# A change to a kernel

A Trainium2 kernel in raw Bass. Each change is traced through the code before it is run; then its result is given, and at the end why.

## The inputs

From the reference program:

~~~python
kernel_name = 'mk_prb_d1_jaxref_r8_83dc16'
~~~

The reference program's inputs, by name, type and shape:

~~~text
L0_attn_hidden_states: float32 [4, 1024, 256]
L0_attn_w_q: float32 [256, 256]
L0_attn_w_k: float32 [256, 256]
L0_attn_w_v: float32 [256, 256]
L0_attn_w_o: float32 [256, 256]
L0_attn_eg_w1: float32 [64, 256]
L0_attn_eg_b1: float32 [64]
L0_attn_eg_w2: float32 [1, 64]
L0_attn_eg_b2: float32 [1]
L0_attn_memory_gate: float32 [16]
L0_attn_fine_memories: float32 [4, 16, 16, 16]
L0_attn_fine_memory_norms: float32 [4, 16, 16]
L0_ffn_gate_weight: float32 [8, 256]
L0_ffn_w_gate: float32 [8, 176, 256]
L0_ffn_w_up: float32 [8, 176, 256]
L0_ffn_w_down: float32 [8, 256, 176]
L0_ffn_sw_gate: float32 [352, 256]
L0_ffn_sw_up: float32 [352, 256]
L0_ffn_sw_down: float32 [256, 352]
~~~

## The kernel

This version passes the check below. Parts that the changes do not touch are left out, as marked.

~~~python
import numpy as np
import concourse.bass as bass
from concourse import mybir
from contextlib import ExitStack
F32 = mybir.dt.float32
F32R = mybir.dt.float32r
BF16 = mybir.dt.bfloat16
I32 = mybir.dt.int32
ALU = mybir.AluOpType
ACT = mybir.ActivationFunctionType
AX = mybir.AxisListType
P = 128
B, SEQ, H = 4, 1024, 256
T = B * SEQ
NTA = T // P
NT = SEQ // P
NS = 2
ST = SEQ // NS
TS = ST // P
KC = H // P
NH, HD, NM = 16, 16, 4
HH = NH // KC
HE = HD + 1
VC = 32
E, F, FS = 8, 176, 352
TOP = 2
FC = F // 2
G1 = H // 4
EPS = 1e-6
LN_EPS = 1e-5
NP = NH // 2
PP = NP // KC
MV = NM * (HD + 1) + HE
CF = NM * 2 * HD
CC = CF + 2 * HD
WN = CC + 2 * (NM + 1)
BP = 512 // WN
NB3 = -(-NP // BP)
SF = (P, P, FS - 2 * P)
SF_ORDER = (2, 0, 1)
NBLK = TOP * T // P + E - 1
UNROLL = 4
SLOTS = -(-(NBLK + 1) // UNROLL) * UNROLL
NI = SLOTS + 8
WUP = KC * E * 2 * F
WQKV = KC * 3 * H
W_PIECE, Q_PIECE = WUP // B, WQKV // B
D_PIECE = E * 2 * H // B
def places(nc, scope):
    def sb(name, shape, dt=F32):
        return scope.enter_context(nc.sbuf_tensor(name, shape, dt))
    def bank(name):
        return scope.enter_context(nc.psum_tensor(name, [P, 512], F32))
    def sem(name):
        return scope.enter_context(nc.semaphore(name))
    return sb, bank, sem
def three(pe, out, a, b, start, stop):
    pe.matmul(out, a[0], b[0], start=start, stop=False)
    pe.matmul(out, a[0], b[1], start=False, stop=False)
    return pe.matmul(out, a[1], b[0], start=False, stop=stop)
def chain(eng, done, before=0):
    links = [0]
    def link(ins):
        links[0] += 1
        ins.then_inc(done, 1)
        eng.wait_ge(done, before + links[0])
    return link, links
TOKEN_LINKS = 15
def tokens_phase(nc, d, c, w):
    with ExitStack() as scope:
        sb, bank, sem = places(nc, scope)
# ... lines 72 to 102 left out
        old = {"x": x_in[1][:, :, :].rearrange("p t n -> p (t n)"), "w": stage_w[:, :]}
        def carve(buffer, n, m=None):
            size = n * (m or 1)
            part = old[buffer][:, taken[buffer]:taken[buffer] + size]
            taken[buffer] += size
            return part if m is None else part.rearrange("p (n m) -> p n m", m=m)
# ... lines 109 to 137 left out
        s_wh, s_wl, s_dve, s_pool = sem("t_wh"), sem("t_wl"), sem("t_dve"), sem("t_pool")
        POOL_LINKS = 3
        NB = NS * len(SF)
# ... lines 141 to 163 left out
            def tokens(u, index):
                sp.dma_start(x_in[u][:, :, :], x_tok[bass.ds(index, 1), :, :, :]
                             .rearrange("b p t c -> p (b t) c")).then_inc(s_x[u], 16)
# ... lines 167 to 202 left out
        def _(pe):
# ... lines 204 to 207 left out
            with pe.Fori(0, B // 2) as it:
                for u in range(2):
# ... lines 210 to 243 left out
                    def logits(s):
                        pe.wait_ge(s_silu, b * NB + s * len(SF) + 1)
                        pe.wait_ge(s_xl, b * NS * KC + KC + s + 1)
                        if s:
                            pe.wait_ge(s_lg, b * NS + s)
                        for j in range(TS):
                            mm = pe.matmul(ps_a[s][:, j * E:(j + 1) * E],
                                           logitT[SF[2]:SF[2] + E, j * P:(j + 1) * P],
                                           c["ident"][SF[2]:SF[2] + E, SF[2]:SF[2] + E],
                                           start=True, stop=True)
                        mm.then_inc(s_lgT, 1)
                    def down(s):
                        pe.wait_ge(s_hl, b * NB + (s + 1) * len(SF))
                        for j in range(TS):
                            if j % 2 == 0:
                                pe.wait_ge(s_base, b * 2 * NS + 2 * s + j // 2 - 1)
                            for f in range(len(SF)):
                                mm = three(pe, ps_y[j // 2][:, (j % 2) * H:(j % 2 + 1) * H],
                                           [hT[i][0:SF[f], f, j * P:(j + 1) * P] for i in range(2)],
                                           [sd[i][0:SF[f], f, :] for i in range(2)],
                                           f == 0, f == len(SF) - 1)
                            if j % 2:
                                mm.then_inc(s_y, 1)
# ... lines 267 to 280 left out
                    for i in range(NT):
                        mm = pe.matmul(ps_g[0][:, (i + 1) * E:(NT + 1) * E], ones_bf[:, :],
                                       mask[:, i, :].unsqueeze(1).broadcast_to([P, NT - i, E]),
                                       start=False, stop=(i == NT - 1))
                    mm.then_inc(s_pre, 1)
# ... lines 286 to 294 left out
            def normed(b, u, stored):
                act.wait_ge(s_rstd, b + 1)
                act.wait_ge(s_xst[u], stored)
                for t in range(NT):
                    act.activation(xn[u][:, t, :], x_in[u][:, t, :], ACT.Identity,
                                   bias=shift[:, t:t + 1], scale=rstd[:, t:t + 1]).then_inc(s_xn, 1)
# ... lines 301 to 310 left out
                    def silu_of(k):
                        s, f = k // len(SF), SF_ORDER[k % len(SF)]
                        act.wait_ge(s_g, b * NB + k + 1)
                        act.wait_ge(s_gu, b * NB + k - 1)
                        ins = act.activation(silu[0:SF[f], k % 2, :], ps_g[k % 2][0:SF[f], :], ACT.Silu)
                        if f == 2:
                            act.wait_ge(s_lgT, b * NS + s)
                            ins = act.activation(logitT[SF[2]:SF[2] + E, :],
                                                 ps_g[k % 2][SF[2]:SF[2] + E, :], ACT.Copy)
                        ins.then_inc(s_silu, 1)
                    def high(k):
                        s, f = k // len(SF), SF_ORDER[k % len(SF)]
                        act.wait_ge(s_gu, b * NB + k + 1)
                        act.wait_ge(s_y, b * 2 * NS + 2 * s)
                        act.activation(hT[0][0:SF[f], f, :], hf[0:SF[f], k % 2, :], ACT.Copy).then_inc(s_hh, 1)
                    def logits_out(s):
                        act.wait_ge(s_lgT, b * NS + s + 1)
                        act.wait_ge(s_slot, b)
                        act.activation(logit[:, s * TS:(s + 1) * TS, :],
                                       ps_a[s][:, 0:TS * E].rearrange("p (t e) -> p t e", e=E),
                                       ACT.Copy).then_inc(s_lg, 1)
# ... lines 332 to 353 left out
        def _(dve):
# ... lines 355 to 361 left out
            def norm_stats(b, u, loaded):
                dve.wait_ge(s_x[u], loaded)
                dve.wait_ge(s_xn, b * NT)
                for t in range(NT):
                    ins = dve.bn_stats(stats[:, t, :], x_in[u][:, t, :])
                ins.then_inc(s_st, 1)
                dve.wait_ge(s_st, b + 1)
                dve.memset(tick[:, :], 0.0)
                for t in range(NT):
                    ins = dve.bn_aggr(meanvar[:, t, :], stats[:, t, :])
                ins.then_inc(s_mv, 1)
            norm_stats(2, 0, 32)
            dve.wait_ge(c["s_load"], c["n_load"] * 16)
            dve.tensor_copy(before_bf[:, :], c["before"][:, :]).then_inc(s_pro, 1)
# ... lines 376 to 378 left out
            with dve.Fori(0, B // 2) as it:
                for u in range(2):
                    b = it * 2 + (2 + u)
                    link, links = chain(dve, s_dve, b * TOKEN_LINKS)
                    for s in range(NS):
                        for kc in range(KC):
# ... lines 385 to 388 left out
                    def rows_of(k):
                        f = SF_ORDER[k % len(SF)]
                        dve.wait_ge(s_silu, b * NB + k + 1)
                        dve.wait_ge(s_u, b * NB + k + 1)
                        dve.wait_ge(s_hl, b * NB + k - 1)
                        dve.tensor_tensor(hf[0:SF[f], k % 2, :], ps_u[k % 2][0:SF[f], :],
                                          silu[0:SF[f], k % 2, :], ALU.mult).then_inc(s_gu, 1)
                    def low(k):
                        f = SF_ORDER[k % len(SF)]
                        dve.wait_ge(s_hh, b * NB + k + 1)
                        dve.tensor_tensor(hT[1][0:SF[f], f, :], hf[0:SF[f], k % 2, :],
                                          hT[0][0:SF[f], f, :].bitcast(F32), ALU.subtract).then_inc(s_hl, 1)
                    def residual(s):
                        for j in range(2):
                            dve.wait_ge(s_y, b * 2 * NS + 2 * s + j + 1)
                            dve.wait_ge(s_bst[s], b * 16)
                            t = s * TS + 2 * j
                            dve.tensor_tensor(base_sb[:, s, 2 * j:2 * j + 2, :],
                                              ps_y[j][:, :].rearrange("p (t n) -> p t n", n=H),
                                              x_in[u][:, t:t + 2, :], ALU.add).then_inc(s_base, 1)
# ... lines 409 to 424 left out
                    def over_experts(x):
                        return x.unsqueeze(2).broadcast_to([P, NT, E])
                    by_rank = c["rank_e"][:, :].unsqueeze(1).broadcast_to([P, NT, E])
                    dve.wait_ge(s_lg, b * NS + NS)
                    link(dve.tensor_reduce(r_m[:, 0, :], logit[:, :, :], AX.X, ALU.max))
# ... lines 430 to 450 left out
                    link(dve.tensor_tensor(pos[:, :, :], ps_g[0][:, 0:NT * E]
                                           .rearrange("p (t e) -> p t e", e=E),
                                           c["run"][:, :].unsqueeze(1).broadcast_to([P, NT, E]), ALU.add))
                    dve.tensor_tensor(c["run"][:, :], ps_g[0][:, NT * E:(NT + 1) * E], c["run"][:, :],
                                      ALU.add).then_inc(s_pos, 1)
                    link(dve.tensor_tensor(pos[:, :, :], pos[:, :, :],
                                           c["region"][:, :].unsqueeze(1).broadcast_to([P, NT, E]), ALU.add))
                    dve.tensor_tensor(r_b[:, :, :], r_s[:, 0, :, :], pos[:, :, :], ALU.mult)
                    link(dve.tensor_tensor(r_c[:, :, :], r_s[:, 1, :, :], pos[:, :, :], ALU.mult))
# ... lines 460 to 473 left out
            def per_block(x):
                return x.unsqueeze(1).broadcast_to([P, NI, E])
            link(dve.tensor_scalar(count_f[:, :], c["run"][:, :], float(P - 1), None, ALU.add))
            link(dve.tensor_copy(count_i[:, :], count_f[:, :]))
            link(dve.tensor_scalar(count_i[:, :], count_i[:, :], 7, None, ALU.logical_shift_right))
            link(dve.tensor_copy(count_f[:, :], count_i[:, :]))
            link(dve.memset(first[:, 0:1], 0.0))
            for e in range(E):
                link(dve.tensor_tensor(first[:, e + 1:e + 2], first[:, e:e + 1], count_f[:, e:e + 1], ALU.add))
            link(dve.tensor_scalar(last1[:, :], first[:, E:E + 1], -1.0, None, ALU.add))
            link(dve.tensor_scalar(blk[:, :], c["blk_row"][:, :], last1[:, 0:1], None, ALU.min))
            link(dve.tensor_tensor(ge[:, :, :], blk[:, :].unsqueeze(2).broadcast_to([P, NI, E]),
                                   per_block(first[:, 0:E]), ALU.is_ge))
            dve.tensor_tensor(oh[:, :, 0:E - 1], ge[:, :, 0:E - 1], ge[:, :, 1:E], ALU.subtract)
# ... lines 488 to 490 left out
            link(dve.tensor_reduce(blk_e[:, :], ge[:, :, :], AX.X, ALU.add))
            link(dve.tensor_scalar(blk_e[:, :], blk_e[:, :], -1.0, None, ALU.add))
            link(dve.tensor_tensor(start[:, :], blk[:, :], blk_first[:, :], ALU.subtract))
            link(dve.tensor_scalar(start[:, :], start[:, :], float(P), None, ALU.mult))
            link(dve.scalar_tensor_tensor(start[:, :], blk_e[:, :], float(T), start[:, :], ALU.mult, ALU.add))
            link(dve.memset(e_f[:, 0:2], 0.0))
# ... lines 497 to 506 left out
            link(dve.tensor_tensor(moved[:, :, :], c["picks"][:, :, :, :].rearrange("p k t e -> p (k t) e"),
                                   shift_e[:, :].unsqueeze(1).broadcast_to([P, TOP * NTA, E]), ALU.mult))
            link(dve.tensor_reduce(moved_s[:, :], moved[:, :, :], AX.X, ALU.add))
            link(dve.tensor_tensor(moved_s[:, :], moved_s[:, :],
                                   c["slots"][:, :, :].rearrange("p k t -> p (k t)"), ALU.add))
            link(dve.tensor_scalar(moved_s[:, :], moved_s[:, :], float(2 * P), None, ALU.add))
            link(dve.tensor_copy(c["from"][:, :], moved_s[:, :]))
            dve.wait_ge(s_exp, 1)
# ... lines 515 to 524 left out
        def _(pool):
# ... lines 526 to 530 left out
            def scale_and_shift(b):
                link, links = chain(pool, s_pool, b * POOL_LINKS)
                pool.wait_ge(s_mv, b + 1)
                link(pool.tensor_tensor(varp[:, :], meanvar[:, :, 1], ln_eps[:, :], ALU.add))
                link(pool.tensor_tensor(rstd[:, :], varp[:, :], half_neg[:, :], ALU.pow))
                link(pool.tensor_tensor(shift[:, :], meanvar[:, :, 0], neg[:, :], ALU.mult))
                pool.tensor_tensor(shift[:, :], shift[:, :], rstd[:, :], ALU.mult).then_inc(s_rstd, 1)
            scale_and_shift(2)
            pool.wait_ge(s_listed, 16)
            with pool.Fori(0, B // 2) as it:
                for u in range(2):
# ... lines 542 to 548 left out
                    for t in range(NT):
                        for k in range(TOP):
                            pool.indirect_dma_start(
                                d["lists"], bass.IndirectOffsetOnAxis(ap=slot_i[u][:, k, t:t + 1], axis=0),
                                number[u][:, t:t + 1], None).then_inc(s_sc[u], 16)
TABLE_LINKS = 0
def experts_phase(nc, d, c, w):
    with ExitStack() as scope:
        sb, bank, sem = places(nc, scope)
# ... lines 558 to 584 left out
            def numbers(j, buf):
                at = sp.value_load(c["start"][0:1, j], min_val=0, max_val=E * T - P)
                sp.dma_start(g_i[buf][:, :], d["lists"][bass.ds(at, P), :]).then_inc(s_gi[buf], 16)
# ... lines 588 to 612 left out
            def transposed(j_buf, q):
                for kc in range(KC):
                    mm = pe.transpose(ps_x[q][:, kc * P:(kc + 1) * P], xg[j_buf][:, kc * P:(kc + 1) * P],
                                      c["ident"][:, :])
                mm.then_inc(s_xT, 1)
# ... lines 618 to 621 left out
            def down(at_dn, n, q):
                pe.wait_ge(s_hl, n - 1)
                pe.wait_ge(s_y, n - 3)
                for f in range(2):
                    cols = bass.ds(at_dn + f * H, H)
                    mm = three(pe, ps_y[q][:, 0:H], [hb[q][i][:, f, :] for i in range(2)],
                               [w["wd"][i][:, cols] for i in range(2)], f == 0, f == 1)
                mm.then_inc(s_dn, 1)
            with pe.Fori(0, SLOTS // UNROLL) as it:
                word = pe.value_load(c["pack"][0:1, bass.ds(it, 1)], min_val=0, max_val=E ** (UNROLL + 2) - 1)
                def columns(j):
                    expert = word // E ** (j + 2) % E
                    return expert * (2 * F), expert * (2 * H)
# ... lines 635 to 661 left out
            def high_tokens(q):
                act.activation(xb[q][0][:, :, :], ps_x[q][:, 0:H].rearrange("p (k n) -> p k n", k=KC),
                               ACT.Copy).then_inc(s_xh, 1)
# ... lines 665 to 681 left out
        def _(dve):
# ... lines 683 to 685 left out
            for i in range(2):
                ins = (dve.tensor_scalar(hb[0][i][:, :, :], c["ident"][0:FC, :].unsqueeze(1).broadcast_to([FC, 2, P]),
                                       0.0, None, ALU.mult))
            ins.then_inc(s_init, 1)
            for j in range(2):
# ... lines 691 to 693 left out
            def result(n, q, stored):
                dve.wait_ge(s_dn, n - 1)
                dve.wait_ge(s_yst[q], stored)
                dve.tensor_copy(y_sb[q][:, :], ps_y[q][:, 0:H]).then_inc(s_y, 1)
# ... lines 698 to 714 left out
        def _(pool):
# ... lines 716 to 719 left out
            def fetch(buf, seen, loaded):
                pool.wait_ge(s_gi[buf], loaded)
                pool.wait_ge(s_tick, seen - 1)
                pool.tensor_tensor(tick_e[:, :], c["lane"][:, :], c["lane"][:, :],
                                   ALU.add).then_inc(s_tick, 1)
                pool.indirect_dma_start(xg[buf][:, :], None, d["xn"],
                                        bass.IndirectOffsetOnAxis(ap=g_i[buf][:, :], axis=0)
                                        ).then_inc(s_ga[buf], 16)
# ... lines 728 to 738 left out
def attention_order():
    fill = {t: [] for t in range(NT)}
    fill[0] = [("k", 0, 1, 0), ("split", 0, 1, 0), ("v", 0, 4, 0)]
    fill[1] = [("k", 0, 1, 1), None, ("v", 0, 5, 0)]
    fill[2] = [("split", 0, 1, 1), None, ("v", 0, 6, 0)]
    fill[3] = [None, None, ("v", 0, 7, 0)]
    fill[4] = [("xT", 1, 0, 0), ("xT", 1, 0, 1), ("q", 1, 0, 0), ("q", 1, 0, 1)]
    fill[5] = [("split", 1, 0, 0), ("k", 1, 0, 0), ("k", 1, 0, 1), ("v", 1, 0, 0)]
# ... lines 747 to 749 left out
    for t in range(NT):
        more = fill[t] + [None] * 4
        order += [("scores", 0, t, 0), ("scores", 0, t, 1)]
        if t:
# ... lines 754 to 764 left out
        if t == 0:
            order.append(("weights", 0, 0, 0))
        order += [more[1], ("values", 0, t, 0), more[2], ("gate", 0, t, 0)]
        if t < NT - 1:
            order.append(("state", 0, t, 0))
        order += [("local", 0, t, 0), ("rest", 0, t, 0)]
        if t < NT - 1:
            order.append(("fold", 0, t, 0))
# ... lines 773 to 779 left out
ATT_ORDER = attention_order()
NR = 8
NO_BANK = ("weights", "split", "fine", "rest", "fold")
RING = [x for x in ATT_ORDER if x[0] not in NO_BANK]
TURN = {use: n for n, use in enumerate(RING)}
def attention_phase(nc, d, c, w):
    with ExitStack() as scope:
        sb, bank_, sem = places(nc, scope)
        x_in = c["x_in"]
        xT = [sb(f"a_xT{i}", [P, KC, ST], F32R) for i in range(2)]
        sqT, skT = sb("sqT", [P, KC, SEQ]), sb("skT", [P, KC, SEQ])
        v1 = sb("v1", [P, NT, NH, VC])
        pick = c["ident"][:, :].rearrange("p (i n) -> p i n", n=VC)[:, :, 0:HE]
        keep, gate = sb("keep", [P, NH]), sb("gate_s", [P, NH])
        half_b2 = sb("half_b2", [P, 1])
        ones = sb("ones", [P, P])
# ... lines 796 to 811 left out
        state, kvm = sb("state", [P, KC, HH * HE]), sb("kvm", [P, KC, HH * HE])
        den = sb("den", [P, NH])
        rn_of = [sb(f"rn{q}", [P, NP, NM + 1, 2]) for q in range(2)]
        local, coarseT = sb("local", [P, H]), sb("coarseT", [P, KC, P])
        coarse_of = [sb(f"coarse{q}", [P, H]) for q in range(2)]
        hid, e_t = sb("hid", [G1, P]), sb("e_t", [P, 3])
        coef, coef_c = sb("coef", [P, NP, NM, 2]), sb("coef_c", [P, NH])
        rest = sb("rest", [P, H])
        prod = sb("prod", [P, NP, NM, 2 * HD])
        part = prod[:, :, 0:2, :]
# ... lines 822 to 832 left out
        s_gexp, s_nsum, s_pro, s_ones, s_pdve = (
            sem("a_gexp"), sem("a_nsum"), sem("a_pro"), sem("a_ones"), sem("a_pdve"))
        s_dve, s_pool = sem("a_dve"), sem("a_pool")
        s_tick, s_qtot = sem("a_tick"), sem("a_qtot")
        s_ga = [sem(f"a_ga{i}") for i in range(4)]
        s_x = c["s_x"]
        s_bx, s_out, s_fb, s_yc, s_ysum, s_sum = (
            sem("a_bx"), sem("a_out"), sem("a_fb"), sem("a_yc"), sem("a_ysum"),
            sem("a_sum"))
        ready = {name: sem(f"a_ps_{name}") for name in
                 ("xT", "q", "v", "mean", "k", "norms", "keys", "scores", "outT", "coarseT",
                  "hidden", "values", "local", "gate", "state", "oproj")}
        s_valT = sem("a_valT")
        s_xh, s_xl, s_v = sem("a_xh"), sem("a_xl"), sem("a_v")
        s_elu, s_elu_used, s_sq, s_sk = sem("a_elu"), sem("a_elu_used"), sem("a_sq"), sem("a_sk")
        s_ph, s_pl, s_st = ({what: sem(f"a_{n}_{what}") for what in ("q", "k")} for n in ("ph", "pl", "st"))
        s_first = {what: sem(f"a_first_{what}") for what in ("q", "k")}
        s_with = sem("a_with")
        s_mem, s_zero = sem("a_mem"), sem("a_zero")
        s_qmean, s_mean, s_mx, s_mexp = sem("a_qmean"), sem("a_mean"), sem("a_mx"), sem("a_mexp")
        s_ktok, s_probs, s_kvm, s_state, s_local = (
            sem("a_ktok"), sem("a_probs"), sem("a_kvm"), sem("a_state"), sem("a_local"))
        s_coarse, s_coarseT, s_hid, s_e, s_prod = (
            sem("a_coarse"), sem("a_coarseT"), sem("a_hid"), sem("a_e"), sem("a_prod"))
        s_rest, s_att, s_attT = sem("a_rest"), sem("a_att"), sem("a_attT")
        DVE_LINKS, POOL_LINKS = 78, 25
        per_batch = [
            (s_x, 16), (s_bx, 16), (s_out, 16 * NS), (s_fb, 1), (s_tick, NT), (s_qtot, 1), (s_yc, NT),
            (s_ysum, NT), (s_sum, NT), (s_xh, NS * KC), (s_xl, NS * KC), (s_v, NT),
            (s_elu, 2 * NS * KC), (s_sq, NS * KC), (s_sk, NS * KC), (s_qmean, 1), (s_mean, 1), (s_mx, 1),
            (s_mexp, 1), (s_with, NB3 * NT), (s_ktok, NT), (s_probs, 4 * NT), (s_kvm, NT - 1), (s_state, NT - 1),
            (s_local, NT), (s_coarse, NT), (s_coarseT, NT), (s_hid, NT), (s_e, NT), (s_prod, KC * NT),
            (s_rest, NT), (s_att, NT), (s_attT, NT), (s_valT, NT), (s_dve, DVE_LINKS), (s_pool, POOL_LINKS)]
        STACKED = 16 * 3 * NP
        per_batch += [(s_ph[what], NS) for what in "qk"] + [(s_pl[what], NS) for what in "qk"]
        of_sync, of_pool = ((0, 0), (0, 1), (1, 0), (1, 1), (2, 0)), ((2, 1), (3, 0), (3, 1))
        FIRST = 16 * 3 * len(of_pool)
        per_batch += [(s_st[what], NS * STACKED + FIRST) for what in "qk"]
        stage_times = {
            "xT": NS * KC, "q": NS * KC, "v": NT, "mean": 1, "k": NS * KC, "norms": NB3 * NT, "keys": NT,
            "scores": 4 * NT, "outT": NT, "coarseT": NT, "hidden": NT, "values": NT, "local": NT, "gate": NT,
            "state": NT - 1, "oproj": NT}
        per_batch += [(ready[name], n) for name, n in stage_times.items()]
        elus = [(x[0], x[2], x[3]) for x in ATT_ORDER if x[0] in ("q", "k") and x[1] == 1]
        elus += [(x[0], x[2], x[3]) for x in ATT_ORDER if x[0] in ("q", "k") and x[1] == 0]
        elu_turn = {x: i for i, x in enumerate(elus)}
        last_reader = {
            "xT": s_xl, "q": s_elu, "k": s_elu, "v": s_v, "mean": s_mean, "norms": s_with,
            "keys": s_ktok, "scores": s_probs, "outT": s_attT, "coarseT": s_coarseT, "hidden": s_hid,
            "values": s_valT, "local": s_local, "gate": s_e, "state": s_kvm, "oproj": s_sum}
        def nth(name, n, j):
            return {"xT": n * KC + j, "q": n * KC + j, "k": n * KC + j, "scores": 4 * n + j,
                    "norms": NB3 * n + j}.get(name, n) + 1
        def read_count(b, name, n, j):
            if name in ("q", "k"):
                return b * len(elus) + elu_turn[(name, n, j)] + 1
            return b * stage_times[name] + nth(name, n, j)
        def bank(name, n, j):
            if name in NO_BANK:
                return None
            return ring[[TURN[x] for x in RING if x[0] == name and x[2:] == (n, j)][0] % NR]
        def use_bank(pe, b, item, items):
# ... lines 895 to 914 left out
        final = [x for x in ATT_ORDER if x[1] == 0]
        def over_batches(eng, walk, after_first=None):
            walk(0, first)
            if after_first:
                after_first()
            with eng.Fori(1, B) as b:
                walk(b, ATT_ORDER)
            walk(B, final)
        def stack_rows(eng, what, s, heads, signal, parts=parts):
            to = {"q": q_st, "k": k_st}[what]
            for g, r in heads:
                for slot, i in enumerate((0, 1, 0) if what == "q" else (0, 0, 1)):
                    eng.dma_start(to[64 * r + HD * slot:64 * r + HD * (slot + 1), g:NP:PP,
                                     s * ST:(s + 1) * ST].bitcast(F32),
                                  parts[i][(2 * g + r) * HD:(2 * g + r + 1) * HD, :, :].bitcast(F32)
                                  ).then_inc(signal, 16)
# ... lines 931 to 933 left out
            def fetch(b):
                sp.dma_start(x_in[:, :, :], x_src[bass.ds(b - 1, 1), :, :, :].rearrange("b p t c -> p (b t) c")
                             ).then_inc(s_x, 16)
            def stack(what, b, s, heads=tuple((g, r) for g in range(PP) for r in range(2)), of=parts):
                sp.wait_ge(s_pl[what], b * NS + s + 1)
                sp.wait_ge(ready["scores"], (b - 1) * 4 * NT + (s + 1) * 4 * TS)
                stack_rows(sp, what, s, heads, s_st[what], of)
# ... lines 941 to 971 left out
        def _(pe):
# ... lines 973 to 978 left out
            def walk(b, items):
                for item in items:
# ... lines 981 to 1036 left out
                    elif what == "outT":
                        pe.wait_ge(s_att, b * NT + t + 1)
                        for m in range(KC):
                            mm = pe.transpose(ps[:, m * P:(m + 1) * P], att[:, m * P:(m + 1) * P], c["ident"][:, :])
                    elif what == "oproj":
                        pe.wait_ge(s_attT, b * NT + t + 1)
                        for m in range(KC):
                            mm = pe.matmul(ps[:, 0:H], attT[t % 2][:, m, :], c["wo"][:, m, :],
                                           start=(m == 0), stop=(m == KC - 1))
                    elif what == "coarseT":
                        pe.wait_ge(s_coarse, b * NT + t + 1)
                        for m in range(KC):
                            mm = pe.transpose(ps[:, m * P:(m + 1) * P], coarse_of[t % 2][:, m * P:(m + 1) * P],
                                              c["ident"][:, :])
                    elif what == "hidden":
# ... lines 1052 to 1055 left out
                    elif what == "values":
                        pe.wait_ge(s_v, b * NT + t + 1)
                        for g in range(4):
                            pe.wait_ge(s_probs, b * NT * 4 + t * 4 + g + 1)
                            for i in range(4):
                                h = 2 * ((g // 2) * PP + i) + g % 2
                                mm = pe.matmul(ps[VC * i:VC * (i + 1), g * P:(g + 1) * P], v1[:, t, h, :],
                                               probs[:, g, i, :], start=True, stop=True)
                    elif what == "local":
                        if t:
                            pe.wait_ge(s_state, b * (NT - 1) + t)
                            for m in range(KC):
                                pe.matmul(ps[:, m * HH * HE:(m + 1) * HH * HE], sqT[:, m, tok], state[:, m, :],
                                          start=(m == 0), stop=False)
                        pe.wait_ge(s_valT, b * NT + t + 1)
                        for g in range(4):
                            at = (g // 2) * 2 * PP + g % 2
                            mm = pe.matmul(ps[:, 0:NH * HE].rearrange("p (h e) -> p h e", e=HE)
                                           [:, at:at + 2 * PP - 1:2, :], valT[:, g, :], pick,
                                           start=(t == 0 and g == 0), stop=(g == 3))
                    elif what == "gate":
                        pe.wait_ge(s_hid, b * NT + t + 1)
                        mm = pe.matmul(ps[:, 0:1], hid[:, :], c["w2"][:, :], start=True, stop=True)
# ... lines 1079 to 1086 left out
        def _(act):
            act.activation(keep[:, :], c["gate"][:, :], ACT.Exp, scale=-1.0).then_inc(s_gexp, 1)
            def walk(b, items):
                for what, off, n, j in items:
                    bb, t = b + off, n
                    if what == "split":
# ... lines 1093 to 1103 left out
                        continue
                    if what not in ("xT", "q", "k", "v", "keys", "outT", "coarseT", "hidden", "values", "gate",
                                    "mean", "norms"):
                        continue
# ... lines 1108 to 1130 left out
                        act.wait_ge(ready["state"], b * (NT - 1) + t)
                        act.activation(k_tok[:, :], ps[:, 0:H], ACT.Copy).then_inc(s_ktok, 1)
                    elif what == "outT":
                        act.wait_ge(ready["oproj"], b * NT + t - 1)
                        act.activation(attT[t % 2][:, :, :], ps[:, 0:H].rearrange("p (k n) -> p k n", k=KC),
                                       ACT.Copy).then_inc(s_attT, 1)
                        act.wait_ge(s_fb, b + 1)
                        act.wait_ge(s_ga[t % 4], (b - 1) * 32 * TOP + 16 * TOP * (t // 4 + 1))
                        for k in range(TOP):
                            ins = act.activation(yg[t % 4][:, k, :], yg[t % 4][:, k, :], ACT.Copy,
                                                 scale=cw_b[:, k, t:t + 1])
                        ins.then_inc(s_yc, 1)
                    elif what == "coarseT":
                        act.wait_ge(ready["hidden"], b * NT + t)
                        act.activation(coarseT[:, :, :], ps[:, 0:H].rearrange("p (k n) -> p k n", k=KC),
                                       ACT.Copy).then_inc(s_coarseT, 1)
                    elif what == "hidden":
                        act.wait_ge(ready["gate"], b * NT + t)
                        act.activation(hid[:, :], ps[0:G1, 0:P], ACT.Relu, bias=c["b1"][:, 0:1]).then_inc(s_hid, 1)
                    elif what == "values":
                        act.wait_ge(ready["local"], b * NT + t)
                        act.activation(valT[:, :, :], ps[:, :].rearrange("p (g n) -> p g n", g=4),
                                       ACT.Copy).then_inc(s_valT, 1)
                    elif what == "gate":
                        act.wait_ge(s_rest, b * NT + t)
                        act.activation(e_t[:, 0:1], ps[:, 0:1], ACT.Tanh,
                                       bias=half_b2[:, 0:1], scale=0.5).then_inc(s_e, 1)
            over_batches(act, walk, lambda: act.wait_ge(s_pro, 1))
        @block.vector
        def _(dve):
            link, links = chain(dve, s_pdve)
            dve.memset(ones[:, :], 1.0).then_inc(s_ones, 1)
            link(dve.memset(v1[:, :, :, HD:VC], 0.0))
            link(dve.memset(v1[:, :, :, HD:HE], 1.0))
            link(dve.tensor_scalar(half_b2[:, :], c["b2"][:, :], 0.5, None, ALU.mult))
            dve.wait_ge(s_gexp, 1)
            link(dve.tensor_scalar(den[:, :], keep[:, :], 1.0, None, ALU.add))
            link(dve.reciprocal(gate[:, :], den[:, :]))
            link(dve.tensor_scalar(keep[:, :], gate[:, :], -1.0, 1.0, ALU.mult, ALU.add))
            dve.wait_ge(s_nsum, 1)
            link(dve.tensor_copy(nsum[:, 0:NM], ring[NR - 1][:, 0:NM]))
            link(dve.tensor_reduce(nsum[:, NM:NM + 1], nsum[:, 0:NM], AX.X, ALU.add))
            link(dve.tensor_scalar(alive[:, :], nsum[:, :], EPS, None, ALU.is_ge))
            dve.sem_inc(s_nsum, 1)
            hi, lo = mem[:, :, :], low_rows[:, :].rearrange("p (g n) -> p g n", g=NP)
            def memory_parts():
                for m in range(KC):
                    for i in range(NM):
                        dve.tensor_tensor(norm_bd[:, m, :, i, :],
                                          c["same_head"][:, :].rearrange("p (g r) -> p g r", r=2),
                                          c["norms"][:, m, i:i + 1].unsqueeze(2).broadcast_to([P, PP, 2]), ALU.mult)
                fine, norms_ = mem[:, :, 0:NM * HD], mem[:, :, NM * HD:NM * (HD + 1)]
                coarse_m, coarse_n = mem[:, :, NM * (HD + 1):MV - 1], mem[:, :, MV - 1]
# ... lines 1184 to 1190 left out
            def memory_rows():
                for r in range(2):
                    dve.tensor_scalar(hi, with_mem[0][:, :, 0:MV], c["hi_of"][:, r:r + 1], None, ALU.mult)
                    link(dve.tensor_scalar(lo, with_mem[1][:, :, 0:MV], c["lo_of"][:, r:r + 1], None, ALU.mult))
                    of_fine = mem_st[:, :, 0:CF].rearrange("p g (n r e) -> p g n r e", r=2, e=HD)
                    of_norms = mem_st[:, :, CC:WN].rearrange("p g (n r) -> p g n r", r=2)
# ... lines 1197 to 1204 left out
            def walk(b, items):
                link, links = chain(dve, s_dve, b * DVE_LINKS)
                for what, off, n, j in items:
                    bb, t = b + off, n
                    if what in ("v", "coarseT", "keys", "hidden", "outT", "values", "gate"):
                        continue
                    if what == "split":
# ... lines 1212 to 1221 left out
                    ps = bank(what, n, j)
                    rn, coarse = rn_of[t % 2], coarse_of[t % 2]
                    if what == "xT":
                        dve.wait_ge(s_xh, bb * NS * KC + n * KC + j + 1)
# ... lines 1226 to 1250 left out
                    elif what == "mean":
# ... lines 1252 to 1257 left out
                        dve.tensor_tensor(mw[:, :, :, :], mw[:, :, :, :],
                                          mw_m[:, 0, :, :].unsqueeze(2).broadcast_to([P, NP, NM, 2]),
                                          ALU.subtract).then_inc(s_mx, 1)
                    elif what == "weights":
# ... lines 1262 to 1264 left out
                        link(dve.tensor_tensor(mw_m[:, 0, :, :], mw_m[:, 1, :, :],
                                               gate[:, :].rearrange("p (g r) -> p g r", r=2), ALU.mult))
                        link(dve.tensor_tensor(mw[:, :, :, :], mw[:, :, :, :],
                                               mw_m[:, 0, :, :].unsqueeze(2).broadcast_to([P, NP, NM, 2]),
                                               ALU.mult))
                        link(dve.tensor_tensor(mw[:, :, :, :], mw[:, :, :, :],
                                               alive[:, 0:NM].unsqueeze(1).unsqueeze(3)
                                               .broadcast_to([P, NP, NM, 2]), ALU.mult))
                    elif what == "norms":
                        if j < NB3 - 1:
                            continue
                        dve.wait_ge(s_with, b * NB3 * NT + NB3 * (t + 1))
                        both = with_mem[t % 2]
                        link(dve.tensor_scalar(rn[:, :, :, :].rearrange("p g n r -> p g (n r)"),
                                               both[:, :, CC:], EPS, None, ALU.max))
                        link(dve.reciprocal(rn[:, :, :, :], rn[:, :, :, :]))
                        link(dve.tensor_scalar(rn[:, :, NM, :], rn[:, :, NM, :], alive[:, NM:NM + 1],
                                               None, ALU.mult))
                        dve.wait_ge(ready["coarseT"], b * NT + t - 1)
                        dve.wait_ge(s_rest, b * NT + t - 1)
                        dve.tensor_tensor(coarse[:, :].rearrange("p (g r e) -> p g r e", r=2, e=HD),
                                          both[:, :, CF:CC].rearrange("p g (r e) -> p g r e", e=HD),
                                          rn[:, :, NM, :].unsqueeze(3).broadcast_to([P, NP, 2, HD]),
                                          ALU.mult).then_inc(s_coarse, 1)
                    elif what == "scores":
                        dve.wait_ge(ready["scores"], b * 4 * NT + 4 * t + j + 1)
                        dve.wait_ge(ready["values"], b * NT + t)
                        dve.tensor_tensor(probs[:, j, :, :], ps[:, :].rearrange("p (h i) -> p h i", i=P),
                                          c["causal"][:, :].unsqueeze(1).broadcast_to([P, 4, P]),
                                          ALU.mult).then_inc(s_probs, 1)
                    elif what == "local":
                        heads = ps[:, 0:NH * HE].rearrange("p (h e) -> p h e", e=HE)
                        dve.wait_ge(ready["local"], b * NT + t + 1)
                        link(dve.tensor_scalar(den[:, :], heads[:, :, HD], EPS, None, ALU.max))
                        link(dve.reciprocal(den[:, :], den[:, :]))
                        link(dve.tensor_tensor(den[:, :], den[:, :], keep[:, :], ALU.mult))
                        dve.tensor_tensor(local[:, :].rearrange("p (h e) -> p h e", e=HD), heads[:, :, 0:HD],
                                          den[:, :].unsqueeze(2).broadcast_to([P, NH, HD]),
                                          ALU.mult).then_inc(s_local, 1)
                    elif what == "rest":
                        dve.wait_ge(s_e, b * NT + t + 1)
                        dve.tensor_scalar(e_t[:, 1:2], e_t[:, 0:1], 0.5, 0.5, ALU.mult, ALU.add)
                        link(dve.tensor_scalar(e_t[:, 2:3], e_t[:, 0:1], -0.5, 0.5, ALU.mult, ALU.add))
                        dve.scalar_tensor_tensor(coef[:, :, :, :].rearrange("p g n r -> p g (n r)"),
                                                 rn[:, :, 0:NM, :].rearrange("p g n r -> p g (n r)"),
                                                 e_t[:, 1:2], mw[:, :, :, :].rearrange("p g n r -> p g (n r)"),
                                                 ALU.mult, ALU.mult)
                        link(dve.tensor_scalar(coef_c[:, :], gate[:, :], e_t[:, 2:3], None, ALU.mult))
                        dve.wait_ge(s_att, b * NT + t)
                        link(dve.tensor_tensor(rest[:, :].rearrange("p (h e) -> p h e", e=HD),
                                               coarse[:, :].rearrange("p (h e) -> p h e", e=HD),
                                               coef_c[:, :].unsqueeze(2).broadcast_to([P, NH, HD]), ALU.mult))
                        dve.wait_ge(s_local, b * NT + t + 1)
                        dve.tensor_tensor(rest[:, :], rest[:, :], local[:, :], ALU.add).then_inc(s_rest, 1)
                    elif what == "state":
                        dve.wait_ge(ready["state"], b * (NT - 1) + t + 1)
                        kv = kvm if t else state
                        if t == 0:
                            dve.wait_ge(ready["local"], b * NT)
                        ins = dve.tensor_tensor(kv[:, :, :].rearrange("p k (h e) -> p k h e", e=HE),
                                                ps[:, 0:KC * HH * HE].rearrange("p (k h e) -> p k h e", k=KC, e=HE),
                                                c["same_head"][:, :].unsqueeze(1).unsqueeze(3)
                                                .broadcast_to([P, KC, HH, HE]), ALU.mult)
                        ins.then_inc(s_kvm, 1)
                    elif what == "fold":
                        dve.wait_ge(s_kvm, b * (NT - 1) + t + 1)
                        if t:
                            dve.wait_ge(ready["local"], b * NT + t + 1)
                            dve.tensor_tensor(state[:, :, :], state[:, :, :], kvm[:, :, :],
                                              ALU.add).then_inc(s_state, 1)
                        else:
                            dve.sem_inc(s_state, 1)
                    elif what == "fine":
                        if j == 0:
                            dve.wait_ge(s_att, b * NT + t)
                        half = slice(j * PP, (j + 1) * PP)
                        dve.tensor_tensor(prod[:, half, :, :].rearrange("p g n (r e) -> p g (n r) e", e=HD),
                                          with_mem[t % 2][:, half, 0:CF].rearrange("p g (m e) -> p g m e", e=HD),
                                          coef[:, half, :, :].rearrange("p g n r -> p g (n r)").unsqueeze(3)
                                          .broadcast_to([P, PP, NM * 2, HD]), ALU.mult).then_inc(s_prod, 1)
                    elif what == "oproj":
                        dve.wait_ge(ready["oproj"], b * NT + t + 1)
                        dve.wait_ge(s_ysum, b * NT + t + 1)
                        dve.tensor_tensor(total[:, t, :], ps[:, 0:H], total[:, t, :], ALU.add).then_inc(s_sum, 1)
                assert items is first or links[0] == DVE_LINKS, links[0]
            over_batches(dve, walk)
        @block.gpsimd
        def _(pool):
            for signal, count in per_batch + [(s_elu_used, 2 * NS * KC)]:
                pool.sem_inc(signal, count)
            for s in range(NS):
                for r in range(2):
                    pool.memset(q_st[64 * r + 2 * HD:64 * (r + 1), :, s * ST:(s + 1) * ST].bitcast(F32), 0.0
                                ).then_inc(s_zero, 1)
                    pool.wait_ge(s_zero, 2 * s + r + 1)
                if s == 0:
                    for what, of in (("q", parts), ("k", first_k)):
                        pool.wait_ge(s_pl[what], NS + 1)
                        stack_rows(pool, what, 0, of_pool, s_first[what], of)
            def walk(b, items):
                if items is first:
                    return
                link, links = chain(pool, s_pool, b * POOL_LINKS)
                for i in range(4):
                    pool.wait_ge(s_ga[i], (b - 1) * 32 * TOP)
                pool.wait_ge(s_yc, b * NT)
                link(pool.tensor_copy(from_b[:, :, :], c["from"][:, :, bass.ds((b - 1) * NT, NT)]))
                pool.tensor_copy(cw_b[:, :, :], c["cw"][:, :, bass.ds((b - 1) * NT, NT)]).then_inc(s_fb, 1)
                def fetch(t):
                    pool.wait_ge(s_tick, b * NT + t)
                    pool.tensor_tensor(tick_a[:, :], c["lane"][:, :], c["lane"][:, :],
                                       ALU.add).then_inc(s_tick, 1)
                    for k in range(TOP):
                        pool.indirect_dma_start(
                            yg[t % 4][:, k, :], None, d["grouped_y"],
                            bass.IndirectOffsetOnAxis(ap=from_b[:, k, t:t + 1], axis=0)).then_inc(s_ga[t % 4], 16)
                pool.wait_ge(s_ysum, b * NT)
                for t in range(4):
                    fetch(t)
                for what, _, t, j in [x for x in items if x[1] == 0]:
                    if what == "outT":
                        pool.wait_ge(s_bx, b * 16 + 16)
                        pool.wait_ge(s_yc, b * NT + t + 1)
                        link(pool.tensor_tensor(yg[t % 4][:, 0, :], yg[t % 4][:, 0, :], yg[t % 4][:, 1, :], ALU.add))
                        pool.tensor_tensor(total[:, t, :], total[:, t, :], yg[t % 4][:, 0, :],
                                           ALU.add).then_inc(s_ysum, 1)
                        if t < 4:
                            pool.wait_ge(s_ysum, b * NT + t + 1)
                            fetch(t + 4)
                    elif what == "fine" and j == KC - 1:
                        pool.wait_ge(s_prod, b * KC * NT + KC * (t + 1))
                        pool.wait_ge(s_rest, b * NT + t + 1)
                        link(pool.tensor_tensor(part[:, :, :, :], prod[:, :, 0:2, :], prod[:, :, 2:4, :], ALU.add))
                        pool.wait_ge(ready["outT"], b * NT + t)
                        link(pool.tensor_tensor(att[:, :].rearrange("p (g n) -> p g n", g=NP),
                                                part[:, :, 0, :], part[:, :, 1, :], ALU.add))
                        pool.tensor_tensor(att[:, :], att[:, :], rest[:, :], ALU.add).then_inc(s_att, 1)
                assert links[0] == POOL_LINKS, links[0]
            over_batches(pool, walk)
def build(nc, d):
    with ExitStack() as scope:
        sb, _, sem = places(nc, scope)
        c = {name: sb(name, list(shape)) for name, shape in (
            ("ident", (P, P)), ("before", (P, P)), ("causal", (P, P)), ("same_head", (P, HH)), ("hi_of", (P, 2)), ("lo_of", (P, 2)), ("rank_e", (P, E)), ("region", (P, E)), ("blk_row", (P, NI)),
            ("lane", (P, 1)), ("wo", (P, KC, H)), ("w1", (P, KC, G1)), ("b1", (G1, 1)), ("w2", (G1, 1)),
            ("b2", (P, 1)), ("gate", (P, NH)), ("norms", (P, KC, NM)))}
        c["number"] = sb("number", [P, NTA], I32)
        loads = []
        for name, t in c.items():
            if len(t.shape) == 3:
                loads.append((t[:, :, :], d[name].rearrange("(k p) n -> p k n", p=P)))
            else:
                loads.append((t[:, :], d[name]))
        c["loads"], c["n_load"], c["s_load"] = loads, len(loads), sem("c_load")
# ... lines 1419 to 1431 left out
def kernel(**inputs):
# ... lines 1433 to 1436 left out
    def chunks(x):
        return np.stack([x[k * P:(k + 1) * P] for k in range(KC)], 1)
    def stacked(x):
        x = x.reshape(NP, 2, 1, HD, -1).transpose(1, 2, 3, 0, 4)
        return np.broadcast_to(x, (2, 4, HD, NP, x.shape[-1])).reshape(P, -1)
    gate_up = np.concatenate([a["L0_ffn_w_gate"], a["L0_ffn_w_up"]], 1)
    qkv = np.concatenate([a["L0_attn_w_q"], a["L0_attn_w_k"], a["L0_attn_w_v"]])
    arrays = {
# ... lines 1445 to 1455 left out
        "w2": a["L0_attn_eg_w2"].T,
        "b2": np.broadcast_to(a["L0_attn_eg_b2"].reshape(1, 1), (P, 1)),
        "gate": np.broadcast_to(a["L0_attn_memory_gate"].reshape(1, NH), (P, NH)),
        "mem": stacked(a["L0_attn_fine_memories"].transpose(1, 2, 0, 3).reshape(NH, HD, NM * HD)),
        "mem_norms": stacked(a["L0_attn_fine_memory_norms"].transpose(1, 2, 0)),
        "norms": a["L0_attn_fine_memory_norms"].transpose(1, 2, 0).reshape(H, NM),
# ... lines 1462 to 1465 left out
        "lo_of": np.stack([(part // 64 == k) & (part // HD % 4 == 2) for k in range(2)], 1).astype(np.float32),
        "same_head": (part[:, None] // HD == np.arange(HH)[None, :]).astype(np.float32),
        "rank_e": np.broadcast_to(np.arange(E, 0, -1).astype(np.float32), (P, E)),
        "region": np.broadcast_to((np.arange(E) * T).astype(np.float32), (P, E)),
        "blk_row": np.broadcast_to(np.arange(NI).astype(np.float32), (P, NI)),
        "number": (np.arange(NTA)[None, :] * P + part[:, None]).astype(np.int32),
        "lane": part.astype(np.float32).reshape(P, 1),
    }
    nc = _bacc.Bacc("TRN2", target_bir_lowering=False, num_devices=1)
    arrays = {k: np.ascontiguousarray(v) for k, v in arrays.items()}
    d = {k: nc.dram_tensor("in_" + k, v.shape, mybir.dt.from_np(v.dtype), kind="ExternalInput").ap()
         for k, v in arrays.items()}
    d["lists"] = nc.dram_tensor("d_lists", (E * T, 1), I32, kind="Internal").ap()
    for name, rows in (("xn", T), ("base", T), ("grouped_y", (SLOTS + 1) * P)):
        d[name] = nc.dram_tensor("d_" + name, (rows, H), F32, kind="Internal").ap()
    d["out"] = nc.dram_tensor("out", (T, H), F32, kind="ExternalOutput").ap()
# ... lines 1482 to 1485 left out
~~~

## The check

Each version is built for the chip and then run in the instruction-level simulator with its race detector on. The run must end, and the outputs must be finite and agree with the reference within bounds. A version can fail by a data race, a semaphore race, a deadlock, NaN or inf, wrong values, a read of memory that it has not written, or a refusal by the build. The simulator fills memory that was never written with NaN and refuses most reads of bytes that still belong to an earlier tile.

## Change 1, to the kernel above

~~~diff
--- before.py
+++ after.py
@@ -855,14 +855,15 @@
         s_coarse, s_coarseT, s_hid, s_e, s_prod = (
             sem("a_coarse"), sem("a_coarseT"), sem("a_hid"), sem("a_e"), sem("a_prod"))
         s_rest, s_att, s_attT = sem("a_rest"), sem("a_att"), sem("a_attT")
-        DVE_LINKS, POOL_LINKS = 78, 25
+        s_coef = sem("a_coef")
+        DVE_LINKS, POOL_LINKS = 62, 33
         per_batch = [
             (s_x, 16), (s_bx, 16), (s_out, 16 * NS), (s_fb, 1), (s_tick, NT), (s_qtot, 1), (s_yc, NT),
             (s_ysum, NT), (s_sum, NT), (s_xh, NS * KC), (s_xl, NS * KC), (s_v, NT),
             (s_elu, 2 * NS * KC), (s_sq, NS * KC), (s_sk, NS * KC), (s_qmean, 1), (s_mean, 1), (s_mx, 1),
             (s_mexp, 1), (s_with, NB3 * NT), (s_ktok, NT), (s_probs, 4 * NT), (s_kvm, NT - 1), (s_state, NT - 1),
             (s_local, NT), (s_coarse, NT), (s_coarseT, NT), (s_hid, NT), (s_e, NT), (s_prod, KC * NT),
-            (s_rest, NT), (s_att, NT), (s_attT, NT), (s_valT, NT), (s_dve, DVE_LINKS), (s_pool, POOL_LINKS)]
+            (s_coef, NT), (s_rest, NT), (s_att, NT), (s_attT, NT), (s_valT, NT), (s_dve, DVE_LINKS), (s_pool, POOL_LINKS)]
         STACKED = 16 * 3 * NP
         per_batch += [(s_ph[what], NS) for what in "qk"] + [(s_pl[what], NS) for what in "qk"]
         of_sync, of_pool = ((0, 0), (0, 1), (1, 0), (1, 1), (2, 0)), ((2, 1), (3, 0), (3, 1))
@@ -1152,7 +1153,7 @@
                         act.activation(valT[:, :, :], ps[:, :].rearrange("p (g n) -> p g n", g=4),
                                        ACT.Copy).then_inc(s_valT, 1)
                     elif what == "gate":
-                        act.wait_ge(s_rest, b * NT + t)
+                        act.wait_ge(s_coef, b * NT + t)
                         act.activation(e_t[:, 0:1], ps[:, 0:1], ACT.Tanh,
                                        bias=half_b2[:, 0:1], scale=0.5).then_inc(s_e, 1)
             over_batches(act, walk, lambda: act.wait_ge(s_pro, 1))
@@ -1298,6 +1299,7 @@
                         link(dve.tensor_scalar(den[:, :], heads[:, :, HD], EPS, None, ALU.max))
                         link(dve.reciprocal(den[:, :], den[:, :]))
                         link(dve.tensor_tensor(den[:, :], den[:, :], keep[:, :], ALU.mult))
+                        dve.wait_ge(s_rest, b * NT + t)
                         dve.tensor_tensor(local[:, :].rearrange("p (h e) -> p h e", e=HD), heads[:, :, 0:HD],
                                           den[:, :].unsqueeze(2).broadcast_to([P, NH, HD]),
                                           ALU.mult).then_inc(s_local, 1)
@@ -1309,13 +1311,7 @@
                                                  rn[:, :, 0:NM, :].rearrange("p g n r -> p g (n r)"),
                                                  e_t[:, 1:2], mw[:, :, :, :].rearrange("p g n r -> p g (n r)"),
                                                  ALU.mult, ALU.mult)
-                        link(dve.tensor_scalar(coef_c[:, :], gate[:, :], e_t[:, 2:3], None, ALU.mult))
-                        dve.wait_ge(s_att, b * NT + t)
-                        link(dve.tensor_tensor(rest[:, :].rearrange("p (h e) -> p h e", e=HD),
-                                               coarse[:, :].rearrange("p (h e) -> p h e", e=HD),
-                                               coef_c[:, :].unsqueeze(2).broadcast_to([P, NH, HD]), ALU.mult))
-                        dve.wait_ge(s_local, b * NT + t + 1)
-                        dve.tensor_tensor(rest[:, :], rest[:, :], local[:, :], ALU.add).then_inc(s_rest, 1)
+                        dve.tensor_scalar(coef_c[:, :], gate[:, :], e_t[:, 2:3], None, ALU.mult).then_inc(s_coef, 1)
                     elif what == "state":
                         dve.wait_ge(ready["state"], b * (NT - 1) + t + 1)
                         kv = kvm if t else state
@@ -1336,6 +1332,7 @@
                             dve.sem_inc(s_state, 1)
                     elif what == "fine":
                         if j == 0:
+                            dve.wait_ge(s_coef, b * NT + t + 1)
                             dve.wait_ge(s_att, b * NT + t)
                         half = slice(j * PP, (j + 1) * PP)
                         dve.tensor_tensor(prod[:, half, :, :].rearrange("p g n (r e) -> p g (n r) e", e=HD),
@@ -1391,6 +1388,14 @@
                         if t < 4:
                             pool.wait_ge(s_ysum, b * NT + t + 1)
                             fetch(t + 4)
+                    elif what == "rest":
+                        pool.wait_ge(s_coef, b * NT + t + 1)
+                        pool.wait_ge(s_att, b * NT + t)
+                        link(pool.tensor_tensor(rest[:, :].rearrange("p (h e) -> p h e", e=HD),
+                                                coarse_of[t % 2][:, :].rearrange("p (h e) -> p h e", e=HD),
+                                                coef_c[:, :].unsqueeze(2).broadcast_to([P, NH, HD]), ALU.mult))
+                        pool.wait_ge(s_local, b * NT + t + 1)
+                        pool.tensor_tensor(rest[:, :], rest[:, :], local[:, :], ALU.add).then_inc(s_rest, 1)
                     elif what == "fine" and j == KC - 1:
                         pool.wait_ge(s_prod, b * KC * NT + KC * (t + 1))
                         pool.wait_ge(s_rest, b * NT + t + 1)
~~~

### Trace

1. The hunks in diff order.
   - A new semaphore `s_coef` is added. `DVE_LINKS` goes from 78 to 62 and `POOL_LINKS` from 25 to 33.
   - `(s_coef, NT)` joins `per_batch`.
   - The ScalarE `gate` item waits on `s_coef` instead of `s_rest` before writing `e_t[:, 0:1]`.
   - VectorE `local` waits on `s_rest >= b*NT+t` before writing `local`.
   - VectorE `rest` keeps `e_t`, `coef` and `coef_c`. It loses the two ops on `rest` and the waits on `s_att` and `s_local`.
   - VectorE `fine` with j 0 gains a wait on `s_coef`.
   - GpSimd gains a `rest` branch that reads `coarse_of[t % 2]`, `coef_c` and `local`, and writes `rest`.

2. Link counts. VectorE loses the link on `coef_c` and the link on the `rest` multiply, 2 for each of 8 tiles, so 78 - 16 = 62. The GpSimd links before the change are one for `from_b`, one in each of 8 `outT` items and two in each of 8 last `fine` items: 1 + 8 + 16 = 25. One more per `rest` gives 33. `rest` items have offset 0, so they are in both `ATT_ORDER` and `final`, and `[x for x in items if x[1] == 0]` keeps them. Both asserts hold. `chain` starts at `b * POOL_LINKS`, and `per_batch` pre-adds the same constant, so at b = 1 the first link waits for 34 from a base of 33.

3. `s_coef` values. GpSimd adds NT = 8 at the start. At b = 1, t = 0 the `gate` item waits for 8, which the initial add meets. VectorE `rest` waits for `s_e`, which follows that gate, and only then raises `s_coef` to 9. Can the VectorE increment come before the initial add and meet another wait? No: the chain `s_coef` 8, `s_e`, VectorE increment orders them. At t = 4 the gate waits for 12, at t = 7 for 15. At b = 2, t = 0 it waits for 16, which is the end of batch 1. One engine alone increments after the start.

4. `s_rest` now has GpSimd as its only source, for both the initial 8 and the per-tile steps. At b = 1 `local` for t = 0 waits for 8, for t = 1 waits for 9 (rest 0 done), for t = 7 waits for 15. These levels have a single increment stream.

5. `e_t` reuse. Could ScalarE overwrite `e_t[:, 0:1]` while VectorE still reads it? The two reads come from the `e_t[:, 1:2]` and linked `e_t[:, 2:3]` ops, and the `s_coef` increment sits on `coef_c` two ops later. The Trainium skill's PSUM page states VectorE's queue is strict FIFO. The link also waits for the second read outright, so gate t waiting for `b*NT+t` is behind all readers of tile t-1.

6. `coef` written then read. The removed link after `coef_c` used to confirm `coef`, and the skill's VectorE page warns that the drain alone does not protect a same-engine read after write. `fine` now has `dve.wait_ge(s_coef, b * NT + t + 1)` at j 0, on an increment attached to the op after the `coef` write. Half j 1 comes behind it. `coef_c` itself reads `e_t[:, 2:3]`, which is linked. That closes it.

7. `coef_c` is written by VectorE and read by GpSimd. The read for tile t waits for `s_coef` at `b*NT+t+1`. The overwrite at tile t needs rest t-1 finished: `local` for t has waited for `s_rest >= b*NT+t`, and `attention_order` appends `("local", 0, t, 0), ("rest", 0, t, 0)` in that order. The first GpSimd op, which reads `coef_c`, is linked before the op that raises `s_rest`. Across batches, t = 0 waits for `b*NT`, meaning rest 7 of the previous batch.

8. `local` has the same protection: GpSimd reads it after `s_local >= b*NT+t+1`, and VectorE overwrites it after `s_rest >= b*NT+t`. The increment is on the reading op itself.

9. `coarse_of[t % 2]`. VectorE writes it in `norms`, whose increment goes to `s_coarse`, and GpSimd does not wait on that semaphore. Is the write covered? `norms` t must precede the `coef` op of tile t, which reads `rn` of the same tile. The links on `den` and on `e_t` between them wait on later VectorE instructions, so the coarse write is complete before `s_coef` rises. For the overwrite, `norms` t waits for `s_rest >= b*NT+t-1`, which is rest t-2, the last user of that slot. For t = 2 at b = 1 this is 9, rest 0. At t = 0 of b = 2 it is 15, rest 6.

10. `rest` buffer. The multiply waits for `s_att >= b*NT+t`, so the final `att` add of tile t-1, its reader, is done. Multiply to in-place add is linked. The reader in `fine` waits for `s_rest >= b*NT+t+1`. All ops keep each partition on its own core, and the waits cover the engine's rule on consecutive instructions anyway.

11. Deadlock. GpSimd must meet `fine` t-1 before `rest` t and `rest` t before `fine` t. Parts of `attention_order` are left out, but the old VectorE `rest` waited for `s_att` of t-1, which needed VectorE's own `fine` t-1 increments earlier in the same list. And `fine` t used `coef` from `rest` t earlier in that list. GpSimd walks the same list. The new wait in `local` t is on GpSimd's `rest` t-1, an earlier item; GpSimd's preceding work, including `outT` items with `s_bx` and `s_yc`, was already required by VectorE for `s_att` of t-1 at the adjacent old `rest` item. `rest` t on GpSimd waits only for the VectorE part of the same item, `local` t, and the earlier `att`. No cycle appears.

12. Removed waits. `s_att` before `prod` writes remains in `fine`. An unseen wait on `s_rest` would still imply `coef`, `local` and the previous `att`, since GpSimd waits on all three before raising it. `den` is read by `local` and rewritten at the next tile, with the `e_t` link between.

13. Legality. `rest`, `coarse`, `coef_c` and `local` are all `sb(...)` float32 tensors, so GpSimd touches no PSUM. Shapes are [P, 16, 16] with a broadcast last dim, equal on all operands. No buffer grows; one semaphore is added within the scoped phase. The arithmetic is the same multiply and add, so the values stay.

14. Weighing up. No fault was found. The riskiest new access is the GpSimd read of `coef_c` against the next VectorE write; `dve.wait_ge(s_rest, b * NT + t)` in `local` closes it. The remaining doubt is the hidden part of `walk` and of the order list. The forecast is a pass.

Verdict before the run: it passes the check (chance of passing: 90 in 100).

### Result

The version passed the check. It also gave the right result on a Trainium2 chip.

## Why change 1 passed

A near version failed with a data race:

~~~text
RaceCondition: Single-core race (core 0)
READ(coef) without proper synchronization with prior op WRITE(coef) which is DVE instruction #716, but this READ is only synchronized with DVE instructions through #715.
Prior Instruction I-6165 : DVE TensorScalarPtr wait:S[a_dve]>=R[DVE_tmp_6162] out=[dt.float32@coef_set:[[64, 128], [1, 64]]] in=[dt.float32@rn0_set:[[80, 128], [10, 8], [1, 8]], dt.float32@e_t_set+1:[[3, 128], [1, 1]], dt.float32@mw_set:[[64, 128], [1, 64]]] op0=AluOpType.mult reverse0=False op1=AluOpType.mult reverse1=False apply_transpose=False is_tensor_scalar_addr=False is_scalar_tensor_tensor=True is_tensor_tensor_scan=False negate_second_output=False 
[cut]
~~~

From that version to this one:

~~~diff
--- before.py
+++ after.py
@@ -1333,4 +1333,5 @@
                     elif what == "fine":
                         if j == 0:
+                            dve.wait_ge(s_coef, b * NT + t + 1)
                             dve.wait_ge(s_att, b * NT + t)
                         half = slice(j * PP, (j + 1) * PP)
~~~

The easiest place to break was `coef`, which VectorE writes in `rest` and reads itself in `fine`. Before the change, `link(dve.tensor_scalar(coef_c[:, :], ...))` waited on a later VectorE op and so covered the `coef` write. The change turns that link into a bare `.then_inc(s_coef, 1)`, which makes VectorE wait for nothing. The last link before the write is the one on `e_t[:, 2:3]`. The other wait in `fine`, `dve.wait_ge(s_att, b * NT + t)`, covers only the previous tile's `att`.

The near version lacks `dve.wait_ge(s_coef, b * NT + t + 1)`. Its message names the write of `coef` as DVE instruction #716, while the read is synchronized only through #715. #715 is likely the linked `e_t[:, 2:3]` op, printed just before the `coef` op. With the line restored, `fine` waits for `coef_c`, the op after `coef`, to complete.

The rule is that a same-engine read after write on VectorE needs a semaphore wait or an explicit drain. The message enforces it, and the Trainium skill's VectorE page says that the DRAIN after every op does not make it safe. Across engines, `pool.wait_ge(s_coef, ...)` orders the reads of `coef_c` and `coarse`, `dve.wait_ge(s_rest, b * NT + t)` in `local` guards the overwrites of `coef_c` and `local`, and `dve.wait_ge(s_rest, b * NT + t - 1)` in `norms` guards that of `coarse`.

The trace in hindsight. The forecast was right. Step 6 decided it: it saw that the link was gone, and closed the `coef` read with the line whose absence fails in the near version. Step 14 ranks the overwrite of `coef_c` as the riskiest access; that one is closed too, but the run shows the failure only for `coef`. Step 11 leaned on the left-out part of `attention_order`, and step 12 on left-out parts of `walk`. The pass settles the doubt about a deadlock and about unseen waits for this build. The recount agrees: 78 - 16 = 62, 25 + 8 = 33, and a wait value of 9 for `norms` at b = 1, t = 2.

To carry over. When part of a VectorE chain moves to another engine and a linked op becomes a bare increment, list every buffer that the old wait covered, including those written by earlier ops and read later on VectorE itself. Find for each a wait that the reading engine makes before the read (for one that VectorE itself reads, a wait or an explicit drain).
